# A change to a kernel

A Trainium2 kernel in raw Bass. Each change is traced through the code before it is run; then its result is given, and at the end why.

## The inputs

From the reference program:

~~~python
kernel_name = 'mk_seq_preln_d1_jaxref_r8_8492e7'
~~~

The reference program's inputs, by name, type and shape:

~~~text
L0_attn_x: float32 [2, 1024, 128]
L0_attn_h_filter: float32 [4, 128]
L0_attn_g_filter: float32 [4, 128]
L0_attn_h_synth: float32 [4, 128]
L0_attn_g_synth: float32 [4, 128]
L0_attn_norm_gamma: float32 [128]
L0_attn_norm_beta: float32 [128]
L0_ffn_gate_w: float32 [16, 128]
L0_ffn_up_w: float32 [16, 512, 128]
L0_ffn_up_b: float32 [16, 512]
L0_ffn_gw: float32 [16, 512, 128]
L0_ffn_gb: float32 [16, 512]
L0_ffn_down_w: float32 [16, 128, 512]
L0_ffn_down_b: float32 [16, 128]
L0_ffn_sh_gate_w: float32 [256, 128]
L0_ffn_sh_up_w: float32 [256, 128]
L0_ffn_sh_down_w: float32 [128, 256]
~~~

## The kernel

This version passes the check below. Parts that the changes do not touch are left out, as marked.

~~~python
from contextlib import ExitStack
import concourse.bass as bass
from concourse import mybir
ALU = mybir.AluOpType
ACT = mybir.ActivationFunctionType
AX = mybir.AxisListType
F32 = mybir.dt.float32
F16 = mybir.dt.float16
BF16 = mybir.dt.bfloat16
I32 = mybir.dt.int32
U32 = mybir.dt.uint32
U16 = mybir.dt.uint16
P = 128
LN_EPS = 1e-5
ATTN_EPS = 1e-6
HEAD = 8
def wavelet_attention_moe(nc, x, packed, weights, shared, down_b, out):
    NB, SEQ, C = x.shape
    TOK = NB * SEQ
    E, _, KINDS, FT, _ = weights.shape
    SHT = shared.shape[1] // KINDS
    CAP = -(-TOK * 2 // E)
    BLK = TOK // 256
    BPB = BLK // NB
    NT = TOK // P
    N1, N2 = SEQ // 2, SEQ // 4
    ROW = C + E
    GBUF = 7
    CH = CAP // P
    BITS = 30
    AHEAD = 11
    BETWEEN = (2, 2, 2, 2, 2, 2, 2, 2, 1, 1, 1, 1, 1, 0, 0, 0)
    LOW = 16
    HI = 16
    ROUND16 = 1.5 * 2 ** 27
    h_rows = nc.dram_tensor("h_rows", [TOK, ROW], F32)
    ctx = ExitStack()
    with ctx:
        ctx.enter_context(nc.allow_low_precision(reason="exact integers"))
        def sb(name, shape, dt=F32):
            return ctx.enter_context(nc.sbuf_tensor(name, shape, dt))
        def sem(name):
            return ctx.enter_context(nc.semaphore(name))
        bank = [ctx.enter_context(nc.psum_tensor(f"bank{i}", [P, 512], F32)) for i in range(8)]
        ident = sb("ident", [P, P])
        same8 = sb("same8", [P, P])
        same8_bf = sb("same8_bf", [P, P], BF16)
        earlier = sb("earlier", [P, P], BF16)
        pick = sb("pick", [P, 8])
        ones = sb("ones", [P, P])
        until = sb("until", [P, P], BF16)
        ahead_of = sb("ahead_of", [P, P], BF16)
        ident_b = sb("ident_b", [P, P], BF16)
        lift = sb("lift", [P, P], BF16)
        SIZES = (4, 8)
        own = {n: pick if n == 8 else sb(f"own{n}", [P, n]) for n in SIZES}
        part = {n: sb(f"part{n}", [P, 2, 8]) for n in SIZES}
        by_x = {n: sb(f"by_x{n}", [P, 8]) for n in SIZES}
        seat = {n: sb(f"seat{n}", [P, 2, n]) for n in SIZES}
        token_no = sb("token_no", [P, 2 * P], F16)
        digit = sb("digit", [P, HI, 8], F16)
        half_pow = sb("half_pow", [P, NT])
        consts = sb("consts", [P, packed.shape[1]])
        taps = consts[:, 0:16]
        gate_wT = consts[:, 16:32]
        biasT = consts[:, 32:160].rearrange("p (k j e) -> p k j e", k=2, j=FT)
        gamma_bc = consts[:, 160:160 + C]
        beta_bc = consts[:, 160 + C:160 + 2 * C]
        kvz = sb("kvz", [P, NB, C + C // HEAD])
        rden = sb("rden", [P, NB, N2 // P, C // HEAD])
        attn_tok = sb("attn_tok", [P, NB, N2 // P, C])
        comb = sb("comb", [P, 2, 3])
        diag = sb("diag", [P, 8, P])
        sh_wT = sb("sh_wT", [P, 6, P])
        centre = sb("centre", [P, P])
        gate_cT = sb("gate_cT", [P, E])
        x1T = sb("x1T", [P, 2, 512])
        logits = sb("logits", [P, 256])
        x_tok = sb("x_tok", [P, NT, C])
        x1 = sb("x1", [P, NT, C])
        hrow = sb("hrow", [P, NT, ROW])
        hT = sb("hT", [P, NT, P])
        wT = sb("wT", [P, E, KINDS, FT, P])
        area = sb("area", [P, 2048 + 4 * 514 + 2 * 516 + 2 * 514 * 2 + 4 * 258])
        at = [0]
        def carve(n, base=None):
            if base is not None:
                at[0] = base
            a = area[:, at[0]:at[0] + n]
            at[0] += n
            return a
        xn_tok = carve(2048, 0).rearrange("p (i c) -> p i c", i=NT)
        xp = carve(4 * 514).rearrange("p (r b n) -> p r b n", r=2, b=NB)
        l1p = carve(2 * 516).rearrange("p (b n) -> p b n", b=NB)
        h1p = carve(2 * 514).rearrange("p (b n) -> p b n", b=NB)
        r1p = carve(2 * 514).rearrange("p (b n) -> p b n", b=NB)
        h2p = carve(2 * 258).rearrange("p (b n) -> p b n", b=NB)
        ap_ = carve(2 * 258).rearrange("p (b n) -> p b n", b=NB)
        hi_flat = carve(2048, 0).bitcast(F16)
        lo_flat = carve(2048).bitcast(F16)
        GROUPS = ((0, 4), (4, 4), (8, 8))
        def hot(flat, g):
            e0, n = GROUPS[g]
            return flat[:, 256 * e0:256 * (e0 + n)].rearrange("p (i a e) -> p i a e", a=HI, e=n)
        mask_T = carve(5 * 256)[:, 0:256].bitcast(BF16).rearrange("p (k n) -> p k n", k=2)
        carve(3 * 128)
        low1 = carve(256)
        both = carve(256)
        carve(128)
        slot_y = carve(256)
        slot_s = carve(256)
        slot_a = carve(256)
        carve(16)
        slot_h = carve(256).bitcast(F16).rearrange("p (k n) -> p k n", k=2)
        ext = carve(256)
        score2 = carve(256)
        halves = score2[:, :].bitcast(U16).rearrange("p (n h) -> p h n", h=2)
        xselT = carve(2 * CAP, 4104).rearrange("p (s n) -> p s n", s=2)
        hidden = carve(2 * FT * CAP).rearrange("p (s j n) -> p s j n", s=2, j=FT)
        eo = carve(2 * CH * C).rearrange("p (s c d) -> p s c d", s=2, c=CH)
        flat_hT = hT[:, :, :].rearrange("p i t -> p (i t)")
        flat_hrow = hrow[:, :, :].rearrange("p i t -> p (i t)")
        gath = flat_hT[:, 0:GBUF * CH * ROW].rearrange("p (s c r) -> p s c r", s=GBUF, c=CH)
        l2f, expf, qf = (flat_hT[:, 512 * k:512 * k + 512] for k in range(3))
        kT = flat_hrow[:, 0:512]
        vT = flat_hrow[:, 512:512 + 4 * 132].rearrange("p (k c) -> p k c", k=4)
        down_b_bc = x_tok
        junk = sb("junk", [P, 3, 256], BF16)
        sgate = sb("sgate", [P, 2, 512])
        SGB = 1024 // CAP
        sgate_e = sgate[:, :, :].rearrange("p t n -> p (t n)").rearrange("p (s n) -> p s n", n=CAP)
        UP_BANKS = [bank[i] for i in (0, 1, 2, 6, 7)]
        def up_bank(q):
            return UP_BANKS[q % len(UP_BANKS)]
        ranks = [v.rearrange("p (r e k) -> p r k e", r=2, k=BLK) for v in (bank[5][:, 0:256], bank[3][:, 0:256])]
        LIFT = 4096.0
        def by_token(v):
            return v[:, :].rearrange("p (r k e) -> p r k e", r=2, k=BLK)
        stats = sb("stats", [P, NT, 6])
        mean_var = sb("mean_var", [P, NT, 2])
        var_eps = sb("var_eps", [P, NT])
        rstd = sb("rstd", [P, NT])
        sum_var = sb("sum_var", [P, NT])
        shift = sb("shift", [P, NT])
        cnt = sb("cnt", [P, 8], BF16)
        neg_half8 = sb("neg_half8", [P, P], BF16)
        below = sb("below", [P, 256], BF16)
        search = sb("search", [P, 16])
        sh_hid = sb("sh_hid", [P, 2, 2, 512])
        sh_up = sb("sh_up", [P, 2, 512])
        sh_down = sb("sh_down", [P, 512])
        diag_c = sh_hid[:, :, :, :].rearrange("p s t n -> p (s t n)")[:, 0:10 * P].rearrange("p (k c) -> p k c", k=10)
        squares = sh_down[:, :].rearrange("p (t c) -> p t c", t=4)
        itab = sb("itab", [P, HI])
        rows = sb("rows", [P, CH, E], U32)
        s_x = [sem(f"s_x{h}") for h in range(2 * NB)]
        s_db_in = sem("s_db_in")
        s_wT = [sem(f"s_wT{e}") for e in range(E)]
        s_shw = sem("s_shw")
        s_ident = sem("s_ident")
        s_pool = sem("s_pool")
        s_masks = sem("s_masks")
        s_diag = sem("s_diag")
        s_comb = sem("s_comb")
        s_rstd = sem("s_rstd")
        s_sq = sem("s_sq")
        s_sumrstd = sem("s_sumrstd")
        s_const = sem("s_const")
        s_shift = sem("s_shift")
        s_pad = sem("s_pad")
        s_xnv = sem("s_xnv")
        s_xna = sem("s_xna")
        s_h1 = sem("s_h1")
        s_h1a = sem("s_h1a")
        s_h1v = sem("s_h1v")
        s_h2 = sem("s_h2")
        s_vT = sem("s_vT")
        s_kT = sem("s_kT")
        s_attn = sem("s_attn")
        s_attnT = sem("s_attnT")
# ... lines 181 to 208 left out
        s_hT = sem("s_hT")
# ... lines 210 to 218 left out
        s_shg = sem("s_shg")
        s_shu = sem("s_shu")
        s_shdn = sem("s_shdn")
        s_shupe = sem("s_shupe")
# ... lines 223 to 258 left out
        PHASE = ((1, 0), (0, 1), (1, 1), (0, 2))
        TAPS = (((0, 0), (1, 1), (2, 2)), ((3, 1), (4, 2)))
        def tap_sum(f, k):
            return (taps[:, 8 + 4 * f:9 + 4 * f], comb[:, f, 2:3], taps[:, 11 + 4 * f:12 + 4 * f],
                    comb[:, f, 0:1], comb[:, f, 1:2])[k]
        NORMS = [("x", 0), ("x", 1), ("x1", 0), ("x1", 1), ("x1", 2), ("x1", 3)]
        def norm_no(kind, g):
            return NORMS.index((kind, g)) + 1
        def norm_tiles_of(n):
            kind, g = NORMS[n - 1]
            return tiles(g) if kind == "x" else group(g)
        LAST = NT // 4 - 1
        def group(g):
            return slice(4 * g, 4 * g + 4)
        SUMS = [group(0), group(1), group(2), slice(NT - 4, NT - 2), slice(NT - 2, NT)]
        def psum_t(i):
            return bank[i // 4][:, (i % 4) * P:(i % 4 + 1) * P]
        def tiles(b):
            return slice(b * NT // NB, (b + 1) * NT // NB)
        ROUNDS = [b for b in range(BITS - LOW - 2, -1, -2)] + [b for b in range(LOW - 2, -1, -2)]
        PERIOD = 5
        ODD_BANK = (bank[5], bank[4])
        ROUNDS_HIGH = (BITS - LOW) // 2
        def table_of(g):
            n = HI * GROUPS[g][1]
            return (bank[6][0:n, 0:n], bank[7][0:n, 0:n], bank[5][0:n, 384:384 + n])[g]
        def spread_of(g):
            return bank[5][:, 256 + 16 * g:256 + 16 * g + CH * GROUPS[g][1]]
        def keys_of(r):
            return halves[:, 1, :] if r < ROUNDS_HIGH else both[:, :]
# ... lines 289 to 291 left out
            def load_x(h):
                sp.dma_start(x_tok[:, 4 * h:4 * h + 4, :].rearrange("p (k r) c -> p k (r c)", r=2),
                             x_v[:, 2 * h:2 * h + 2, :]).then_inc(s_x[h], 16)
# ... lines 295 to 323 left out
        def _(pool):
            step = [0]
            def link(ins):
                step[0] += 1
                ins.then_inc(s_pool, 1)
                pool.wait_ge(s_pool, step[0])
# ... lines 330 to 348 left out
            pool.tensor_copy(same8_bf[:, :], same8[:, :])
            pool.tensor_scalar(neg_half8[:, :], same8[:, :], -0.5, 0.0, ALU.mult, ALU.add)
            pool.memset(cnt[:, 4:6], 0.0)
            pool.memset(cnt[:, 6:7], float(P))
            pool.affine_select(out=earlier[:, :], in_=same8[:, :], compare_op=ALU.is_ge, fill=0.0, base=-1,
                               pattern=[[1, P]], channel_multiplier=-1)
            pool.iota(digit[:, :, :], pattern=[[-1, HI], [0, 8]], base=-1, channel_multiplier=0,
                      allow_small_or_imprecise_dtypes=True)
            pool.iota(token_no[:, :], pattern=[[1, 2], [256, BLK], [0, E]], base=0, channel_multiplier=2,
                      allow_small_or_imprecise_dtypes=True).then_inc(s_masks, 1)
            def norm_scale(n):
                w = norm_tiles_of(n)
                pool.wait_ge(s_stats, n)
                pool.tensor_tensor(rstd[:, w], var_eps[:, w], half_pow[:, w], ALU.pow).then_inc(s_rstd, 1)
            def sum_scale(n):
                w = SUMS[n]
                pool.wait_ge(s_sq, n + 1)
                link(pool.tensor_scalar(sum_var[:, w], sum_var[:, w], 1.0, LN_EPS, ALU.mult, ALU.add))
                pool.tensor_tensor(sum_var[:, w], sum_var[:, w], half_pow[:, w], ALU.pow).then_inc(s_sumrstd, 1)
            norm_scale(norm_no("x", 0))
            norm_scale(norm_no("x", 1))
            pool.wait_ge(s_pick, len(SIZES))
            for n in SIZES:
                pool.memset(part[n][:, :, :], 1.0)
                for c in range(2):
                    pool.tensor_copy(seat[n][:, c, :], own[n][:, :])
            link(pool.memset(ones[:, :], 1.0))
            pool.affine_select(out=until[:, :], in_=ones[:, :], compare_op=ALU.is_ge, fill=0.0, base=0,
                               pattern=[[1, P]], channel_multiplier=-1)
            pool.affine_select(out=ahead_of[:, :], in_=ones[:, :], compare_op=ALU.is_ge, fill=0.0, base=-1,
                               pattern=[[1, P]], channel_multiplier=-1)
            pool.tensor_scalar(lift[:, :], ident[:, :], LIFT, 0.0, ALU.mult, ALU.add)
            def keep_block(t, first, pattern, n):
                return pool.affine_select(out=t, in_=t, compare_op=ALU.is_ge, fill=0.0, base=first, pattern=pattern,
                                          channel_multiplier=n)
            for n in SIZES:
                keep_block(part[n][:, :, :], 0, [[-8 * n, 2], [-n, 8]], 1)
                last = keep_block(seat[n][:, :, :], 0, [[-8 * n, 2], [0, n]], 1)
            link(last)
            for n in SIZES:
                keep_block(part[n][:, :, :], n - 1, [[8 * n, 2], [n, 8]], -1)
                last = keep_block(seat[n][:, :, :], 8 * n - 1, [[8 * n, 2], [0, n]], -1)
            link(last)
            for n in SIZES:
                last = pool.tensor_tensor(by_x[n][:, :], part[n][:, 0, :], part[n][:, 1, :], ALU.add)
            last.then_inc(s_masks, 1)
            pool.wait_ge(s_xna, NB)
            pool.wait_ge(s_r1v, 1)
            for i in range(8, 12):
                last = pool.tensor_tensor(x_tok[:, i, :], x_tok[:, i, :], beta_bc, ALU.add)
            last.then_inc(s_beta, 1)
            sum_scale(0)
            sum_scale(1)
            norm_scale(norm_no("x1", 0))
            sum_scale(2)
            norm_scale(norm_no("x1", 1))
            sum_scale(3)
            sum_scale(4)
            norm_scale(norm_no("x1", 2))
            norm_scale(norm_no("x1", 3))
            def shared_add(n):
                pool.wait_ge(s_shdn, n + 1)
                for k in range(4):
                    x1_k = x1[:, 4 * n + k, :]
                    last = pool.tensor_tensor(x1_k, sh_down[:, k * P:(k + 1) * P], x1_k, ALU.add)
                last.then_inc(s_base, 1)
            for n in range(LAST):
                for t in range(SHT):
                    pool.wait_ge(s_shsil, SHT * n + t + 1)
                    pool.wait_ge(s_shupe, SHT * n + t + 1)
                    if n >= 2:
                        pool.wait_ge(s_shout, n - 1)
                    for k in range(0, 512, 64):
                        last = pool.tensor_tensor(sh_hid[:, n % 2, t, k:k + 64], sh_up[:, t, k:k + 64],
                                                  sgate[:, t, k:k + 64], ALU.mult)
                    last.then_inc(s_shhid, 1)
                if n:
                    shared_add(n - 1)
            def gather(e, c):
                if c == 0:
                    for g, (e0, _) in enumerate(GROUPS):
                        if e == e0:
                            pool.wait_ge(s_rows, g + 1)
                if e >= GBUF and c == 0:
                    pool.wait_ge(s_eo, CH * (e - GBUF + 1))
                pool.indirect_dma_start(out=gath[:, e % GBUF, c, :], out_offset=None, in_=h_rows[:, :],
                                        in_offset=bass.IndirectOffsetOnAxis(ap=rows[:, c, e:e + 1], axis=0),
                                        ).then_inc(s_gath[e % GBUF], 16)
            def scatter(e):
                if e == 0:
                    pool.wait_ge(s_store, 16 * (NT // 4))
                else:
                    pool.wait_ge(s_scat, 16 * CH * e)
                for c in range(CH):
                    pool.wait_ge(s_eo, CH * e + c + 1)
                    pool.indirect_dma_start(out=out_rows, in_=eo[:, e % 2, c, :], in_offset=None,
                                            out_offset=bass.IndirectOffsetOnAxis(ap=rows[:, c, e:e + 1], axis=0),
                                            compute_op=ALU.add).then_inc(s_scat, 16)
            pool.wait_ge(s_hstore, 16 * NB)
            for chunk in range(AHEAD):
                gather(*divmod(chunk, CH))
            chunk = AHEAD
            for e in range(E):
                scatter(e)
                for _ in range(BETWEEN[e]):
                    gather(*divmod(chunk, CH))
                    chunk += 1
        def weigh(act, e):
            act.wait_ge(s_eb, e + 1)
            for c in range(CH):
                act.activation(eo[:, e % 2, c, :], eo[:, e % 2, c, :], ACT.Copy,
                               scale=gath[:, e % GBUF, c, C + e:C + e + 1]).then_inc(s_eo, 1)
        @block.scalar
        def _(act):
            def diagonals(dst, src, scales):
                for k, scale in enumerate(scales):
                    last = act.activation(dst[:, k, :], src, ACT.Copy, scale=scale)
                last.then_inc(s_diag, 1)
            def norm_tiles(those, dst, src):
                for i in those:
                    last = act.activation(dst(i), src(i), ACT.Identity, bias=shift[:, i:i + 1],
                                          scale=rstd[:, i:i + 1])
                return last
            def norm_x(b):
                act.wait_ge(s_shift, b + 1)
                norm_tiles(range(8 * b + 1, 8 * b + 8, 2), lambda i: xn_tok[:, i, :],
                           lambda i: x_tok[:, i, :]).then_inc(s_xna, 1)
            def keep_xp(b, r):
                act.wait_ge(s_xnT, 2 * b + r + 1)
                act.copy(xp[:, r, b, 1:N1 + 1], bank[2 * b + r][:, :]).then_inc(s_xp, 1)
            act.wait_ge(s_ident, 1)
            act.wait_ge(s_const, 16)
            diagonals(diag[:, 0:4, :], ident[:, :], [taps[:, 4 + k:5 + k] for k in range(4)])
            act.wait_ge(s_gcp, 1)
            act.copy(gate_cT[:, :], bank[6][:, 0:E]).then_inc(s_gc, 1)
            norm_x(0)
            act.wait_ge(s_pad, 1)
            keep_xp(0, 0)
            keep_xp(0, 1)
            norm_x(1)
            keep_xp(1, 0)
            keep_xp(1, 1)
            act.wait_ge(s_comb, 1)
            act.wait_ge(s_centre, 1)
            diagonals(diag_c[:, 5:10, :], centre[:, :], [tap_sum(1, k) for k in range(5)])
            act.wait_ge(s_h1, 1)
            act.copy(h1p[:, 0, 1:N1 + 1], bank[4][:, :]).then_inc(s_h1a, 1)
            diagonals(diag[:, 6:8, :], ident[:, :], [tap_sum(1, k) for k in (3, 4)])
            diagonals(diag[:, 4:6, :], ident[:, :], [tap_sum(0, k) for k in (3, 4)])
            act.wait_ge(s_l2, 1)
            act.activation(expf[:, :], l2f[:, :], ACT.Exp).then_inc(s_exp, 1)
            act.wait_ge(s_qvT, 1)
            act.copy(vT[:, :, 0:C], bank[6][:, :].rearrange("p (k c) -> p k c", k=4)).then_inc(s_vT, 1)
            act.wait_ge(s_qvT, 2)
            act.copy(kT[:, :], bank[7][:, :]).then_inc(s_kT, 1)
            diagonals(diag_c[:, 0:5, :], centre[:, :], [tap_sum(0, k) for k in range(5)])
            act.wait_ge(s_attnT, 2)
            act.copy(ap_[:, 1, 1:N2 + 1], bank[7][:, 0:N2]).then_inc(s_apa, 1)
            def keep_odd(b):
                act.wait_ge(s_up2, b + 1)
                act.copy(r1p[:, b, 2:N1 + 2:2], ODD_BANK[b][:, 0:N2]).then_inc(s_r1a, 1)
            keep_odd(0)
            def square_sum(g):
                act.wait_ge(s_up1, g + 1)
                if g:
                    act.wait_ge(s_sq, g)
                for i in range(4 * g, 4 * g + 4):
                    if i == NT - 2:
                        last.then_inc(s_sq, 1)
                    last = act.activation(squares[:, i % 4, :], psum_t(i), ACT.Square, scale=C ** -0.5, accum_out=sum_var[:, i:i + 1])
                last.then_inc(s_sq, 1)
            def features(those):
                act.wait_ge(s_shift, norm_no("x1", those[0] // 4))
                return norm_tiles(those, lambda i: hrow[:, i, 0:C], lambda i: x1[:, i, :])
            def keep_x1T(g):
                act.wait_ge(s_x1Tp, g + 1)
                act.copy(x1T[:, g % 2, :], bank[6 + g % 2][:, :]).then_inc(s_x1T, 1)
            def keep_hT(g):
                act.wait_ge(s_hTp, g + 1)
                act.copy(hT[:, group(g), :].rearrange("p i t -> p (i t)"), bank[6 + g % 2][:, :]).then_inc(s_hT, 1)
# ... lines 529 to 542 left out
            def keep_down(n):
                act.wait_ge(s_shout, n + 1)
                if n:
                    act.wait_ge(s_base, n)
                act.copy(sh_down[:, :], bank[4][:, :]).then_inc(s_shdn, 1)
            def count_third(r):
                act.wait_ge(s_cand, r + 1)
                if r == 0:
                    act.wait_ge(s_score, 1)
                act.activation(below[:, :], keys_of(r), ACT.Sign, bias=search[:, 4:5], scale=-1.0,
                               accum_out=cnt[:, 2:3]).then_inc(s_cnta, 1)
            def keep_shared(n, part):
                t, kind = divmod(part, 2)
                if kind:
                    act.wait_ge(s_shu, SHT * n + t + 1)
                    act.copy(sh_up[:, t, :], bank[2 + t][:, :]).then_inc(s_shupe, 1)
                    return
                if n:
                    act.wait_ge(s_shhid, SHT * (n - 1) + t + 1)
                act.wait_ge(s_shg, SHT * n + t + 1)
                act.activation(sgate[:, t, :], bank[t][:, :], ACT.Silu).then_inc(s_shsil, 1)
            def keep_part(r):
                n, part = divmod(r, PERIOD)
                if part < 4:
                    keep_shared(n, part)
                elif n:
                    keep_down(n - 1)
# ... lines 570 to 594 left out
            for q in range(E * FT):
# ... lines 596 to 599 left out
                act.activation(sgate_e[:, q % SGB, :], up_bank(q)[:, CAP:2 * CAP], ACT.Silu,
                               bias=biasT[:, 1, j, e:e + 1]).then_inc(s_sil, 1)
                if (q == FT + 1 or j == 2 and e > 1):
                    weigh(act, e - 1)
            weigh(act, E - 1)
        @block.vector
        def _(dve):
            step = [0]
            def link(ins):
                step[0] += 1
                ins.then_inc(s_dve, 1)
                dve.wait_ge(s_dve, step[0])
            def row_stats(n, src):
                w = norm_tiles_of(n)
                for i in range(w.start, w.stop):
                    if n <= NB and i % 4 == 0:
                        dve.wait_ge(s_x[i // 4], 16)
                    last = dve.bn_stats(stats[:, i, :], src(i))
                link(last)
                for i in range(w.start, w.stop):
                    last = dve.bn_aggr(mean_var[:, i, :], stats[:, i, :])
                link(last)
                dve.tensor_scalar(var_eps[:, w], mean_var[:, w, 1], LN_EPS, None, ALU.add).then_inc(s_stats, 1)
            def norm_shift(n):
                w = norm_tiles_of(n)
                dve.wait_ge(s_rstd, n)
                dve.scalar_tensor_tensor(shift[:, w], mean_var[:, w, 0], -1.0, rstd[:, w], ALU.mult, ALU.mult).then_inc(s_shift, 1)
            def norm_tiles(those, dst, src):
                for i in those:
                    last = dve.tensor_scalar(dst(i), src(i), rstd[:, i:i + 1], shift[:, i:i + 1], ALU.mult, ALU.add)
                return last
            dve.wait_ge(s_ident, 1)
            dve.tensor_reduce(pick[:, :], ident[:, :].rearrange("p (a e) -> p e a", e=8), AX.X, ALU.add).then_inc(s_pick, 1)
            for n in SIZES:
                if n != 8:
                    dve.tensor_reduce(own[n][:, :], ident[:, 0:HI * n].rearrange("p (a e) -> p e a", e=n), AX.X,
# ... lines 636 to 662 left out
            def level2(dst, t0, k):
                src = l1p[:, :, k:k + N1:2]
                if k == 0:
                    return dve.tensor_scalar(dst, src, taps[:, t0:t0 + 1], None, ALU.mult)
                return dve.scalar_tensor_tensor(dst, src, taps[:, t0 + k:t0 + k + 1], dst, ALU.mult, ALU.add)
            def level1_even(k, part):
                return dve.scalar_tensor_tensor(r1p[:, :, 1:N1 + 1:2], h2p[:, :, k:k + N2], tap_sum(1, k), part,
                                                ALU.mult, ALU.add)
            def high1(k):
                r, o = PHASE[k]
                dst, src = h1p[:, 1, 1:N1 + 1], xp[:, r, 1, o:o + N1]
                if k == 0:
                    return dve.tensor_scalar(dst, src, taps[:, 4:5], None, ALU.mult)
                return dve.scalar_tensor_tensor(dst, src, taps[:, 4 + k:5 + k], dst, ALU.mult, ALU.add)
# ... lines 677 to 712 left out
            def finish_even(b):
                dve.wait_ge((s_apv, s_apa)[b], 1)
                dst = r1p[:, b, 1:N1 + 1:2]
                for k, o in TAPS[0]:
                    ins = dve.scalar_tensor_tensor(dst, ap_[:, b, o:o + N2], tap_sum(0, k), dst, ALU.mult, ALU.add)
                    if k < 2:
                        link(ins)
                ins.then_inc(s_r1v, 1)
# ... lines 721 to 725 left out
            def add_beta(g):
                dve.tensor_tensor(x_tok[:, group(g), :], x_tok[:, group(g), :],
                                  beta_bc.unsqueeze(1).to_broadcast([P, 4, C]), ALU.add)
# ... lines 729 to 731 left out
            def x1_t(i):
                return x1[:, i, :]
            def block_out(g):
                for n in (g,) if g < LAST else (3, 4):
                    w = SUMS[n]
                    dve.wait_ge(s_sumrstd, n + 1)
                    if g == LAST:
                        dve.wait_ge(s_sq, LAST + 2)
                    for i in range(w.start, w.stop):
                        last = dve.scalar_tensor_tensor(x1[:, i, :], psum_t(i), sum_var[:, i:i + 1], gamma_bc,
                                                        ALU.mult, ALU.mult)
                    link(last)
                    last = dve.tensor_tensor(x1[:, w, :], x1[:, w, :], x_tok[:, w, :], ALU.add)
                last.then_inc(s_x1b, 1)
            def stats_of_x1(g):
                dve.wait_ge(s_x1b, g + 1)
                row_stats(norm_no("x1", g), x1_t)
            def features(g):
                dve.wait_ge(s_shift, norm_no("x1", g))
                norm_tiles(range(4 * g, 4 * g + 4), lambda i: hrow[:, i, 0:C], x1_t).then_inc(s_hnv, 1)
# ... lines 752 to 779 left out
            def raise_thr(step_up):
                return dve.scalar_tensor_tensor(thr, reached, step_up, thr, ALU.mult, ALU.add)
# ... lines 782 to 798 left out
                                       accum_out=reached))
                if bit:
                    dve.scalar_tensor_tensor(cand, reached.to_broadcast([P, 3]), unit * (1 << bit), base, ALU.mult,
                                             ALU.add).then_inc(s_cand, 1)
                    dve.wait_ge(s_cand, r + 2)
                    owed = unit * (1 << bit)
                else:
                    owed = None
                    link(raise_thr(unit * (1 << bit)))
                    link(dve.tensor_scalar(found, thr, 0.5 * unit, None, ALU.add))
                    if keys is high:
                        dve.scalar_tensor_tensor(both, high, found, low1, ALU.subtract, ALU.add)
                        dve.memset(thr, 0.5 * 2.0 ** -LOW)
                        for k in range(3):
                            last = dve.memset(cand[:, k:k + 1], float((k + 1) << ROUNDS[r + 1]) * 2.0 ** -LOW + 0.5 * 2.0 ** -LOW)
                        last.then_inc(s_cand, 1)
                        dve.wait_ge(s_cand, r + 2)
                        keys = both
            dve.tensor_scalar(junk[:, 0, :], both, found, 0.0, ALU.is_gt, ALU.add,
                              accum_out=cnt[:, 0:1]).then_inc(s_mask, 1)
            dve.tensor_scalar(junk[:, 1, :], both, found, 0.0, ALU.is_equal, ALU.add,
                              accum_out=cnt[:, 1:2]).then_inc(s_mask, 1)
            dve.wait_ge(s_maskT, 2)
            dve.tensor_copy(mask_T[:, 1, :], bank[7][:, 0:256]).then_inc(s_eqT, 1)
            dve.wait_ge(s_masks, 2)
            dve.wait_ge(s_rank, 2)
            dve.wait_ge(s_slota, 1)
            link(dve.tensor_tensor(by_token(slot_s), by_token(slot_a), ranks[1], ALU.max))
            link(dve.tensor_scalar(slot_y[:, :], slot_s[:, :], -(HI + 1) / 2, ROUND16, ALU.add, ALU.add))
            link(dve.scalar_tensor_tensor(slot_h[:, 1, :], slot_y[:, :], ROUND16, slot_s[:, :], ALU.subtract,
                                          ALU.subtract))
            def slot_part(k, g, i0, i1):
                e0, n = GROUPS[g]
                part = slot_h[:, k, :].rearrange("p (i e) -> p i e", e=E)[:, i0:i1, e0:e0 + n]
                return (part.unsqueeze(2).to_broadcast([P, i1 - i0, HI, n]),
                        digit[:, :, 0:n].unsqueeze(1).to_broadcast([P, i1 - i0, HI, n]))
            def hot_lo(g, i0, i1):
                part, digits = slot_part(1, g, i0, i1)
                return dve.tensor_tensor(hot(lo_flat, g)[:, i0:i1, :, :], part, digits, ALU.is_equal)
            def times_token(g, i0, i1):
                e0, n = GROUPS[g]
                lo = hot(lo_flat, g)[:, i0:i1, :, :]
                tok_g = token_no[:, :].rearrange("p (i e) -> p i e", e=E)[:, i0:i1, e0:e0 + n]
                return dve.tensor_tensor(lo, lo, tok_g.unsqueeze(2).to_broadcast([P, i1 - i0, HI, n]), ALU.mult)
            def hot_hi(g, i0, i1):
                part, digits = slot_part(0, g, i0, i1)
                return dve.tensor_tensor(hot(hi_flat, g)[:, i0:i1, :, :], part, digits,
                                         ALU.is_equal).then_inc(s_hot, 1)
            def lay_table(g):
                n = GROUPS[g][1]
                m = HI * n
                dve.wait_ge(s_tab, g + 1)
                link(dve.tensor_tensor(ext[0:m, 0:m].rearrange("p (b e) -> p b e", e=n),
                                       table_of(g).rearrange("p (b e) -> p b e", e=n),
                                       own[n][0:m, :].unsqueeze(1).to_broadcast([m, HI, n]), ALU.mult))
                link(dve.tensor_reduce(itab[0:m, :], ext[0:m, 0:m].rearrange("p (b e) -> p b e", e=n), AX.X, ALU.add))
                dve.tensor_tensor(ext[0:m, P:2 * P].rearrange("p (b x) -> p b x", x=8),
                                  itab[0:m, :].unsqueeze(2).to_broadcast([m, HI, 8]),
                                  by_x[n][0:m, :].unsqueeze(1).to_broadcast([m, HI, 8]), ALU.mult).then_inc(s_spreadL, 1)
            def slot_rows(g):
                e0, n = GROUPS[g]
                dve.wait_ge(s_spread, g + 1)
                dve.tensor_copy(rows[:, :, e0:e0 + n],
                                spread_of(g).rearrange("p (c e) -> p c e", c=CH)).then_inc(s_rows, 1)
            def add_shared(n, src):
                x1_n = x1[:, group(n), :].rearrange("p i c -> p (i c)")
                dve.wait_ge(s_shout, n + 1)
                dve.tensor_tensor(x1_n, src[:, :], x1_n, ALU.add).then_inc(s_lastbase, 1)
            link(hot_lo(0, 0, NT))
            times_token(0, 0, NT)
            link(dve.tensor_scalar(slot_h[:, 0, :], slot_y[:, :], HI - LIFT - ROUND16, -1.0 / HI, ALU.add, ALU.mult))
            for half in range(2):
                hot_hi(0, half * NT // 2, (half + 1) * NT // 2)
            link(hot_lo(1, 0, NT))
            lay_table(0)
            slot_rows(0)
            times_token(1, 0, NT)
            for half in range(2):
                hot_hi(1, half * NT // 2, (half + 1) * NT // 2)
            for t in range(SHT):
                dve.wait_ge(s_shsil, SHT * LAST + t + 1)
                dve.wait_ge(s_shu, SHT * LAST + t + 1)
                dve.tensor_tensor(sh_hid[:, LAST % 2, t, :], bank[2 + t][:, :], sgate[:, t, :], ALU.mult).then_inc(s_lasthid, 1)
            add_shared(LAST - 1, bank[4])
            lay_table(1)
            slot_rows(1)
            add_shared(LAST, bank[6])
            def keep_x(e):
                dve.wait_ge(s_xsT, e + 1)
                if e >= 2:
                    dve.wait_ge(s_gu, FT * (e - 1))
                dve.tensor_copy(xselT[:, e % 2, :], bank[5 if e else 3][:, 0:CAP]).then_inc(s_xs, 1)
            keep_x(0)
            LATER = {3: (hot_lo, 0), 4: (hot_lo, 1), 5: (times_token, 0), 6: (times_token, 1),
                     7: (hot_hi, 0), 8: (hot_hi, 1)}
            def add_bias(e):
                dve.wait_ge(s_dn, e + 1)
                if e >= 2:
                    dve.wait_ge(s_scat, 16 * CH * (e - 1))
                dve.tensor_tensor(eo[:, e % 2, :, :], bank[3 + e % 2][:, 0:CAP].rearrange("p (c d) -> p c d", c=CH),
                                  down_b_bc[:, e, :].unsqueeze(1).to_broadcast([P, CH, C]), ALU.add).then_inc(s_eb, 1)
            dve.wait_ge(s_db_in, 16)
            for q in range(E * FT):
                e, j = divmod(q, FT)
                dve.wait_ge(s_sil, q + 1)
                if e >= 2:
                    dve.wait_ge(s_dn, e - 1)
                dve.scalar_tensor_tensor(hidden[:, e % 2, j, :], up_bank(q)[:, 0:CAP], biasT[:, 0, j, e:e + 1],
                                         sgate_e[:, q % SGB, :], ALU.add, ALU.mult).then_inc(s_hid, 1)
                if (q == FT or j == 1 and e > 1):
                    add_bias(e - 1)
                if q in LATER:
                    piece, half = LATER[q]
                    last = piece(2, half * NT // 2, (half + 1) * NT // 2)
                    if piece is hot_lo:
                        link(last)
                if q == 9:
                    lay_table(2)
                if q == 12:
                    slot_rows(2)
                if j == 2 and e + 1 < E:
                    keep_x(e + 1)
            add_bias(E - 1)
        @block.tensor
        def _(pe):
            pe.wait_ge(s_ident, 1)
            def stay_warm(n, spare):
                for _ in range(n):
                    pe.matmul(spare[:, 0:P], ident[:, :], ident[:, :], start=True, stop=True)
            stay_warm(18, bank[7])
            pe.wait_ge(s_centre, 1)
            pe.wait_ge(s_const, 16)
            pe.matmul(bank[6][:, 0:E], centre[:, :], gate_wT, start=True, stop=True).then_inc(s_gcp, 1)
            stay_warm(8, bank[7])
            def turn_xn(b, r):
                pe.wait_ge((s_xnv, s_xna)[r], b + 1)
                for k in range(BPB):
                    last = pe.transpose(bank[2 * b + r][:, k * P:(k + 1) * P], xn_tok[:, 2 * (b * BPB + k) + r, :],
                                        ident[:, :])
                last.then_inc(s_xnT, 1)
            def analyse_high(k):
                r, o = PHASE[k]
                return pe.matmul(bank[4][:, :], diag[:, k, :], xp[:, r, 0, o:o + N1], start=(k == 0), stop=(k == 3))
            turn_xn(0, 0)
            turn_xn(0, 1)
            turn_xn(1, 0)
            pe.wait_ge(s_diag, 1)
            pe.wait_ge(s_xp, 2)
            analyse_high(0)
            analyse_high(1)
            turn_xn(1, 1)
            analyse_high(2)
            analyse_high(3).then_inc(s_h1, 1)
            def place(n, t):
                blk, par = divmod(4 * n + t, 2)
                return blk // BPB, par, (blk % BPB) * P, bank[n][:, t * P:(t + 1) * P]
            def add_xn(n):
                pe.wait_ge(s_xp, 2 * (n // 2) + 2)
                for t in range(4):
                    b, par, m0, dst = place(n, t)
                    pe.matmul(dst, xp[:, par, b, m0 + 1:m0 + 1 + P], ident[:, :], start=(t == 0), stop=False,
                              is_transpose=True, skip_group_check=True)
            def synth(n, those, band, d0):
                for t in those:
                    b, par, m0, dst = place(n, t)
                    for k, o in TAPS[par]:
                        last = pe.matmul(dst, band[:, b, m0 + o:m0 + o + P], diag_c[:, d0 - 4 + k, :], start=False,
                                         stop=(d0 == 4 and o == 2), skip_group_check=True)
                return last
            def synth2_high(n, those=range(4)):
                pe.wait_ge((s_h1a, s_h1v)[n // 2], 1)
                pe.wait_ge(s_diag, 2)
                synth(n, those, h1p, 9)
            def synth2_low(n):
                pe.wait_ge(s_diag, 5)
                pe.wait_ge(s_r1v, n // 2 + 1)
                pe.wait_ge(s_r1a, n // 2 + 1)
                synth(n, range(4), r1p, 4).then_inc(s_up1, 1)
            def synth1_odd(b, band, d0):
                for k, o in TAPS[1]:
                    last = pe.matmul(ODD_BANK[b][:, 0:N2], diag[:, d0 - 3 + k, :], band[:, b, o:o + N2],
                                     start=(d0 == 6 and k == 3), stop=(d0 == 4 and o == 2), skip_group_check=True)
                return last
            add_xn(0)
# ... lines 983 to 1028 left out
            def turn_x1(n):
                pe.wait_ge(s_x1b, n + 1)
                if n >= 2:
                    pe.wait_ge(s_x1T, n - 1)
                for t in range(4):
                    last = pe.transpose(bank[6 + n % 2][:, t * P:(t + 1) * P], x1[:, 4 * n + t, :], ident[:, :])
                last.then_inc(s_x1Tp, 1)
# ... lines 1036 to 1053 left out
            def router(n):
                pe.wait_ge(s_x1T, n + 1)
                for t in range(4):
                    blk, par = divmod(4 * n + t, 2)
                    o = par * P + blk
                    last = pe.matmul(bank[4][:, o:par * P + P:BLK], x1T[:, n % 2, t * P:(t + 1) * P], gate_cT[:, :],
                                     start=True, stop=True)
                return last
            WARM_T = (0, 0, 7, 0)
            WARM_1 = 10
            WARM_I, WARM_E, WARM_S, WARM_L, WARM_C = 5, 3, 6, 3, 4
# ... lines 1065 to 1078 left out
            def count(n):
                pe.wait_ge(s_cand, n)
                pe.matmul(bank[5][:, 509:512], same8_bf[:, :], cnt[:, 4:7], start=True, stop=False, skip_group_check=True)
                pe.wait_ge(s_cnta, n)
                pe.matmul(bank[5][:, 511:512], neg_half8[:, :], cnt[:, 2:3], start=False, stop=False, skip_group_check=True)
                pe.wait_ge(s_cnt, n)
                pe.matmul(bank[5][:, 509:511], same8_bf[:, :], cnt[:, 0:2], start=False, stop=True,
                          skip_group_check=True).then_inc(s_tot, 1)
            def shared_up(n, t, kind):
                if n:
                    pe.wait_ge((s_shsil, s_shupe)[kind], SHT * (n - 1) + t + 1)
                pe.wait_ge(s_hT, n + 1)
                rhs = hT[:, 4 * n:4 * n + 4, :].rearrange("p i t -> p (i t)")
                pe.matmul(bank[2 * kind + t][:, :], sh_wT[:, 2 * kind + t, :], rhs, start=True,
                          stop=True).then_inc((s_shg, s_shu)[kind], 1)
            def shared_down(n, t):
                if n < LAST:
                    pe.wait_ge(s_shhid, SHT * (n + 1))
                else:
                    pe.wait_ge(s_lasthid, SHT)
                if 0 < n < LAST:
                    pe.wait_ge(s_shdn, n)
                for k in range(SHT):
                    last = pe.matmul(bank[6 if n == LAST else 4][:, t * P:(t + 1) * P], sh_hid[:, n % 2, k, t * P:(t + 1) * P], sh_wT[:, 4 + k, :],
                                     start=(k == 0), stop=(k == SHT - 1))
                if t == 3:
                    last.then_inc(s_shout, 1)
            stay_warm(WARM_C, bank[7])
            pe.wait_ge(s_shw, 16)
            pe.wait_ge(s_score, 1)
            for r in range(len(ROUNDS)):
                count(r + 1)
                n, part = divmod(r, PERIOD)
                if n < LAST and part < 4:
                    shared_up(n, part // 2, part % 2)
                    if n:
                        shared_down(n - 1, part)
                if part == 4:
                    stay_warm(WARM_S, bank[6 + n % 2])
                if r in (1, 7, 11):
                    features_T(1 + r // 4)
            for k in range(2):
                pe.wait_ge(s_mask, k + 1)
                for r in range(2):
                    last = pe.matmul(bank[6 + k][:, r * P:(r + 1) * P], junk[:, k, r:256:2], ident_b[:, :],
                                     start=True, stop=True)
                last.then_inc(s_maskT, 1)
            pe.wait_ge(s_masks, 2)
            rank = (bank[5][:, 0:256], bank[3][:, 0:256])
            both_r = lambda m: m[:, :].unsqueeze(1).to_broadcast([P, 2, P])
            def rank_base(k, col, weights_of):
                pe.matmul(rank[k], cnt[:, col:col + 1].to_broadcast([P, P]), both_r(weights_of),
                          start=(col == 0), stop=False, skip_group_check=True)
            rank_base(0, 0, earlier)
            for k in range(2):
                pe.wait_ge((s_gtT, s_eqT)[k], 1)
                if k:
                    rank_base(1, 0, same8_bf)
                    rank_base(1, 1, earlier)
                pe.matmul(rank[k], lift[:, :], mask_T[:, k, :], start=False, stop=False, skip_group_check=True)
                pe.matmul(rank[k], until[:, :], mask_T[:, k, 0:P].unsqueeze(1).to_broadcast([P, 2, P]), start=False,
                          stop=False, skip_group_check=True)
                pe.matmul(rank[k][:, 0:P], ahead_of[:, :], mask_T[:, k, P:2 * P], start=False, stop=False,
                          skip_group_check=True)
                last = pe.matmul(rank[k][:, P:2 * P], until[:, :], mask_T[:, k, P:2 * P], start=False, stop=True,
                                 skip_group_check=True)
                last.then_inc(s_rank, 1)
            for t in range(4):
                shared_down(LAST - 1, t)
            shared_up(LAST, 0, 0)
            stay_warm(WARM_I, bank[7])
            def table(g):
                m = HI * GROUPS[g][1]
                for i in range(NT):
                    if i % (NT // 2) == 0:
                        pe.wait_ge(s_hot, 2 * g + 2 * i // NT + 1)
                    last = pe.matmul(table_of(g), hot(hi_flat, g)[:, i, :, :].rearrange("p a e -> p (a e)"),
                                     hot(lo_flat, g)[:, i, :, :].rearrange("p b e -> p (b e)"), start=(i == 0), stop=(i == NT - 1))
                last.then_inc(s_tab, 1)
            def spread(g):
                n = GROUPS[g][1]
                m = HI * n
                pe.wait_ge(s_spreadL, g + 1)
                pe.matmul(spread_of(g), ext[0:m, P:2 * P], seat[n][0:m, :, :].rearrange("p c e -> p (c e)"), start=True,
                          stop=True).then_inc(s_spread, 1)
            table(0)
            shared_up(LAST, 0, 1)
            spread(0)
            shared_up(LAST, 1, 0)
            shared_up(LAST, 1, 1)
            table(1)
            pe.wait_ge(s_shsil, SHT * (LAST + 1))
            for t in range(4):
                shared_down(LAST, t)
            spread(1)
            stay_warm(WARM_E, bank[7])
            def turn_x(e):
                pe.wait_ge(s_gath[e % GBUF], 16 * CH * (e // GBUF + 1))
                if e:
                    pe.wait_ge(s_xs, e)
                if e == 1:
                    pe.wait_ge(s_rows, 2)
                if e == 3:
                    pe.wait_ge(s_spreadL, 3)
                if e == 4:
                    pe.wait_ge(s_rows, 3)
                for c in range(CH):
                    last = pe.transpose(bank[5 if e else 3][:, c * P:(c + 1) * P], gath[:, e % GBUF, c, 0:C], ident[:, :])
                last.then_inc(s_xsT, 1)
            turn_x(0)
            LAG = 2
            def down(q):
                e, j = divmod(q, FT)
                pe.wait_ge(s_hid, q + 1)
                if j == 0 and e >= 2:
                    pe.wait_ge(s_eb, e - 1)
                for c in range(CH):
                    last = pe.matmul(bank[3 + e % 2][:, c * P:(c + 1) * P], hidden[:, e % 2, j, c * P:(c + 1) * P],
                                     wT[:, e, 2, j, :], start=(j == 0 and c == 0), stop=(j == FT - 1),
                                     skip_group_check=True)
                if j == FT - 1:
                    last.then_inc(s_dn, 1)
            for q in range(E * FT):
                e, j = divmod(q, FT)
                if j == 0:
                    pe.wait_ge(s_wT[e], 16)
                    pe.wait_ge(s_xs, e + 1)
                if q == 3:
                    pe.wait_ge(s_lastbase, 2)
                if q >= len(UP_BANKS):
                    pe.wait_ge(s_hid, q - len(UP_BANKS) + 1)
                pe.matmul(up_bank(q)[:, 0:CAP], wT[:, e, 0, j, :], xselT[:, e % 2, :], start=True, stop=True)
                pe.matmul(up_bank(q)[:, CAP:2 * CAP], wT[:, e, 1, j, :], xselT[:, e % 2, :], start=True,
                          stop=True).then_inc(s_gu, 1)
                if q == FT:
                    down(q - LAG)
                    down(q - 1)
                elif q >= LAG and q != FT + 1:
                    down(q - LAG)
                if q == 9:
                    table(2)
                if q == 12:
                    spread(2)
                if j == 2 and e + 1 < E:
                    turn_x(e + 1)
            for q in range(E * FT - LAG, E * FT):
                down(q)
_OUTS = [((2, 1024, 128), 'float32')]
def _laid_out(inputs):
    import numpy as np
    v = {k: np.asarray(a) for k, a in inputs.items()}
    attn = lambda n: v["L0_attn_" + n]
    ffn = lambda n: v["L0_ffn_" + n]
    E, F, D = ffn("up_w").shape
    ft, sh = F // 128, ffn("sh_up_w").shape[0] // 128
    bias = [b.reshape(E, ft, 128).transpose(2, 1, 0).reshape(128, ft * E) for b in (ffn("up_b"), ffn("gb"))]
    packed = np.concatenate([attn(n).T for n in ("h_filter", "g_filter", "h_synth", "g_synth")]
                            + [ffn("gate_w").T] + bias
                            + [np.broadcast_to(attn(n), (128, D)) for n in ("norm_gamma", "norm_beta")], axis=1)
    rise = [w.reshape(E, ft, 128, D).transpose(0, 3, 1, 2) for w in (ffn("up_w"), ffn("gw"))]
    fall = ffn("down_w").reshape(E, D, ft, 128).transpose(0, 3, 2, 1)
    weights = np.stack(rise + [fall], axis=2)
    s_rise = [w.reshape(sh, 128, D).transpose(2, 0, 1) for w in (ffn("sh_gate_w"), ffn("sh_up_w"))]
    s_fall = ffn("sh_down_w").reshape(D, sh, 128).transpose(2, 1, 0)
    shared = np.concatenate(s_rise + [s_fall], axis=1)
    return {n: np.ascontiguousarray(a) for n, a in (("x", attn("x")), ("packed", packed), ("weights", weights),
                                                    ("shared", shared), ("down_b", ffn("down_b")))}
def kernel(**inputs):
    import numpy as _np
    import concourse.bacc as _bacc
    from concourse import mybir as _mybir
    from concourse.bass_utils import run_bass_kernel_spmd as _run
    nc = _bacc.Bacc("TRN2", target_bir_lowering=False, num_devices=1)
    arrays, args = {}, []
    for name, a in _laid_out(inputs).items():
        arrays[f"in_{name}_dram"] = a
        args.append(nc.dram_tensor(f"in_{name}_dram", a.shape, _mybir.dt.from_np(a.dtype), kind="ExternalInput").ap())
    for i, (shape, dtype) in enumerate(_OUTS):
        dt = _mybir.dt.from_np(_np.dtype(dtype))
        args.append(nc.dram_tensor(f"out_{i}_dram", shape, dt, kind="ExternalOutput").ap())
# ... lines 1259 to 1262 left out
~~~

## The check

Each version is built for the chip and then run in the instruction-level simulator with its race detector on. The run must end, and the outputs must be finite and agree with the reference within bounds. A version can fail by a data race, a semaphore race, a deadlock, NaN or inf, wrong values, a read of memory that it has not written, or a refusal by the build. The simulator fills memory that was never written with NaN and refuses most reads of bytes that still belong to an earlier tile.

## Change 1, to the kernel above

~~~diff
--- before.py
+++ after.py
@@ -52,7 +52,7 @@
         ahead_of = sb("ahead_of", [P, P], BF16)
         ident_b = sb("ident_b", [P, P], BF16)
         lift = sb("lift", [P, P], BF16)
-        SIZES = (4, 8)
+        SIZES = (2, 6, 8)
         own = {n: pick if n == 8 else sb(f"own{n}", [P, n]) for n in SIZES}
         part = {n: sb(f"part{n}", [P, 2, 8]) for n in SIZES}
         by_x = {n: sb(f"by_x{n}", [P, 8]) for n in SIZES}
@@ -98,7 +98,7 @@
         ap_ = carve(2 * 258).rearrange("p (b n) -> p b n", b=NB)
         hi_flat = carve(2048, 0).bitcast(F16)
         lo_flat = carve(2048).bitcast(F16)
-        GROUPS = ((0, 4), (4, 4), (8, 8))
+        GROUPS = ((0, 2), (2, 6), (8, 8))
         def hot(flat, g):
             e0, n = GROUPS[g]
             return flat[:, 256 * e0:256 * (e0 + n)].rearrange("p (i a e) -> p i a e", a=HI, e=n)
@@ -425,6 +425,8 @@
                 if n:
                     shared_add(n - 1)
             def gather(e, c):
+                if e == 5 and c == 0:
+                    pool.wait_ge(s_shu, SHT * (LAST + 1))
                 if c == 0:
                     for g, (e0, _) in enumerate(GROUPS):
                         if e == e0:
@@ -875,13 +877,13 @@
             times_token(1, 0, NT)
             for half in range(2):
                 hot_hi(1, half * NT // 2, (half + 1) * NT // 2)
+            lay_table(1)
+            slot_rows(1)
             for t in range(SHT):
                 dve.wait_ge(s_shsil, SHT * LAST + t + 1)
                 dve.wait_ge(s_shu, SHT * LAST + t + 1)
                 dve.tensor_tensor(sh_hid[:, LAST % 2, t, :], bank[2 + t][:, :], sgate[:, t, :], ALU.mult).then_inc(s_lasthid, 1)
             add_shared(LAST - 1, bank[4])
-            lay_table(1)
-            slot_rows(1)
             add_shared(LAST, bank[6])
             def keep_x(e):
                 dve.wait_ge(s_xsT, e + 1)
@@ -1165,12 +1167,12 @@
             shared_up(LAST, 0, 1)
             spread(0)
             shared_up(LAST, 1, 0)
+            table(1)
+            spread(1)
             shared_up(LAST, 1, 1)
-            table(1)
             pe.wait_ge(s_shsil, SHT * (LAST + 1))
             for t in range(4):
                 shared_down(LAST, t)
-            spread(1)
             stay_warm(WARM_E, bank[7])
             def turn_x(e):
                 pe.wait_ge(s_gath[e % GBUF], 16 * CH * (e // GBUF + 1))
~~~

### Trace

1. The diff, hunk by hunk:
   - `SIZES` becomes (2, 6, 8), so `own`, `part`, `by_x`, `seat` exist for 2 and 6 instead of 4.
   - `GROUPS` becomes (0,2), (2,6), (8,8), which alters `hot`, `table_of` (banks 6, 7, 5), `spread_of` (bank 5) and the `rows` columns.
   - `gather` gets a Pool wait on `s_shu` at expert 5, chunk 0.
   - DVE runs `lay_table(1)`, `slot_rows(1)` before the `sh_hid` products.
   - PE runs `table(1)`, `spread(1)` before `shared_up(LAST, 1, 1)`.

2. SIZES. `keep_block` keeps p from n(8c+x) to n(8c+x)+n-1, for any n, so 16n rows are covered: 32, 96, 128. `own[6]` reduces `ident[:, 0:96]` as (a e), giving p mod 6 for p < 96. Pool waits `s_pick` for `len(SIZES)` = 3; `pick` gives one, and the increment on the `own` reduce is on a left-out line inside the per-size loop, written for any length. The memset of each `part` precedes its selects with `link(...ones...)` between, and each select has a link after it. Every size is written before `by_x`.

3. Space. E=16, FT=4, CAP=256, CH=2. Large tiles: wT 98304, area 32896, x_tok, x1, hT 24576, hrow 9216, sgate, sh_hid, sh_up, sh_down 18432, diag, sh_wT, x1T 11264. The other printed tiles (attn_tok 2048, consts 1664, kvz 1152, junk 1536, logits 1024, the 128-wide masks 3840, and small ones) bring this to roughly 209000 of about 212992. Growth is own +16, part +64, by_x +32, seat +32 = 144 bytes. The printed headroom is near 3.9 KB, so 144 bytes fits.

4. GROUPS shapes. `hot` takes elements 0:512, 512:2048, 2048:4096 of 4096; they are disjoint, and 16·16·n fits each. Tables are bank 6 [32,32], bank 7 [96,96], bank 5 columns 384:512. Spreads occupy bank 5 columns 256:260, 272:284, 288:304, none overlapping. Operands start at partition 0. `digit[:, :, 0:6]` lies inside its 8 columns. `rows` gets columns 0:2, 2:8, 8:16, all sixteen experts.

5. Can the moved blocks deadlock? DVE issues two `hot_hi(1, ...)` first, bringing `s_hot` to 4, before `lay_table(1)` waits `s_tab` ≥ 2. PE's `table(1)` needs `s_hot` 3 and 4. Then `lay_table(1)` raises `s_spreadL` to 2, PE's `spread(1)` raises `s_spread` to 2, and `slot_rows(1)` proceeds. Next PE runs `shared_up(LAST, 1, 1)`, which waits `s_shupe` ≥ 6 from earlier ACT work on n < LAST. DVE's product waits `s_shu` 7 and 8, both then available. No cycle.

6. PSUM reuse. Does `spread(1)` write bank 5 while `slot_rows(0)` reads it? `slot_rows(0)` precedes `lay_table(1)` in the strict FIFO of DVE, and `s_spreadL` 2 comes after linked steps. Does `stay_warm(WARM_E, bank[7])` hit DVE reading table 1? `spread(1)` on PE already waited `s_spreadL` 2, after that read. Bank 3, rewritten by `shared_up(LAST, 1, 1)`, held `ranks[1]`; its DVE read is linked ahead of every `hot_hi`. Bank 6 table 0 is read before `s_spreadL` 1, which `spread(0)` takes before `shared_down(LAST, t)` writes it.

7. `ext` reuse: `lay_table(1)` overwrites columns P:2P that `spread(0)` reads. `slot_rows(0)` waits `s_spread` ≥ 1 earlier on DVE, which closes it.

8. Early gathers. `gath` aliases `hT`, 288 elements per slot. Experts 2, 3, 4 start at `s_rows` ≥ 2 and cover up to 1440, tile 11.25; those tiles belong to groups 0 to 2, whose `shared_up` reads precede the tables on PE. `shared_up(LAST, ...)` reads 1536:2048. Slot 5 is 1440:1728, overlapping tile 12. The early `s_rows` 2 no longer follows `shared_up(LAST, 1, 1)`, so could the gather overwrite its operand? The new `pool.wait_ge(s_shu, SHT * (LAST + 1))` demands 8 = 2·4, reached only by that last matmul; matmuls finish in program order, so all four readers are done. Chunk 10 is (5,0), so the guard stands before (5,1) as well. Slot 6 follows later on Pool.

9. Does that Pool wait deadlock? Its source needs ACT's `s_shupe` 6 and Pool's earlier `s_shhid` work, all ahead of the gathers. `s_shu` increments come from PE alone, so the count is unambiguous.

10. Later uses. `turn_x(1)` in bank 5 still waits `s_rows` 2; group 2 is unchanged in its `LATER` pieces. `shared_down(LAST, t)` waits `s_lasthid` before banks 2 and 3 are reused, and `s_lastbase` 2 still guards bank 6.

11. Weighing: no fault stands. The riskiest new access is expert 5's gather into slot 5 over `hT` tile 12; the `s_shu` wait of 8 closes it. The forecast is that the version passes.

Verdict before the run: it passes the check (chance of passing: 90 in 100).

### Result

The version passed the check. It also gave the right result on a Trainium2 chip.

## Why change 1 passed

A near version failed with a data race:

~~~text
RaceCondition: Single-core race (core 0)
WRITE(hT) without proper synchronization with prior op READ(hT) which is PE instruction #392, but this WRITE is only synchronized with PE instructions through #391. The current op is SDMA packets on SWDGE queue 0 (qPoolDynamic) engines 0,1,2,3,4,5,6,7,8,9,10,11,12,13,14,15 (#10 on engine 0).
Prior Instruction I-2303 :  PE Matmult wait:S[s_hT]>=4 out=[dt.float32@bank3_set:[[512, 128], [1, 512]]] in=[dt.float32@hT_set+1536:[[2048, 128], [1, 512]], dt.float32@sh_wT_set+384:[[768, 128], [1, 128]]] start_tensor_calc=True stop_tensor_calc=True tile_size=(128, 128) tile_position=(0, 0)  update:S[s_shu]++1
[cut]
~~~

From that version to this one:

~~~diff
--- before.py
+++ after.py
@@ -426,4 +426,6 @@
                     shared_add(n - 1)
             def gather(e, c):
+                if e == 5 and c == 0:
+                    pool.wait_ge(s_shu, SHT * (LAST + 1))
                 if c == 0:
                     for g, (e0, _) in enumerate(GROUPS):
~~~

The weak place is the gather of expert 5. `gath` is a view of `hT`; a slot is 288 elements, so slot 5 covers 1440:1728, while `shared_up(LAST, ...)` reads 1536:2048. Experts 2 to 7 depend on `s_rows` at 2, and `slot_rows(1)` now follows `spread(1)`, which PE issues before `shared_up(LAST, 1, 1)`. That count therefore says nothing about this matmul.

The near version lacks only `pool.wait_ge(s_shu, SHT * (LAST + 1))`. Its message names a Matmult on PE, instruction #392, reading `hT_set+1536` with `sh_wT_set+384` (weight 3, so `t` = 1, `kind` = 1) into bank3: `shared_up(LAST, 1, 1)`. The SWDGE write is ordered only through #391, likely `spread(1)`'s matmul, which is next before it.

The added wait asks for 8 = 2·4, the value that this matmul's own `.then_inc` sets. The TensorE page says that matmuls complete in program order, so the other three last-group reads are done too. Before change 1, `table(1)` came after `shared_up(LAST, 1, 1)`, so `s_rows` at 2 implied the read was over.

The deciding rule, that a write needs a wait reaching the last reader of those bytes when that reader is on another engine, comes from the message.

The trace in hindsight. Step 8 decided it: it found that `s_rows` 2 no longer follows `shared_up(LAST, 1, 1)` and closed the gap with the wait for 8. Its "overlapping tile 12", echoed in step 11, names too little rather than something untrue: 1440:1728 touches tiles 11, 12 and 13 (1408:1792), and the last group's reads cover 12 and 13. The conclusion holds.

Recounted, the 144 bytes of growth, the 1440 limit, the bank 5 columns and the `s_hot`, `s_shu` and `s_shupe` values are correct. 

Step 2's `s_pick` count rested on a left-out line, and step 3's total on printed tiles only; the pass settles that the version builds with enough space and that the count is reached.

To carry over. When a block that signals a buffer's reuse is moved ahead of a reader on the same engine, check whether the count that the overwriting DMA waits for still comes after the last read of the aliased bytes; if not, a wait from which that reader's completion follows is needed, such as one on its own completion count.
